# Gated state-space mixer, cross-attention and top-two mixture of experts

A Trainium2 kernel in raw Bass, and a series of changes to it. Each change is traced through the code, then its result is given.

Three phases run over sequences of 256 rows: `mixer_phase` writes `x1`, `attention_phase` reads it and writes `x2`, and `experts_phase` turns `x2` into `out`. In each phase every engine has its own list of stages, and `run_steps` runs that list once per step with a lag per stage, so one step works on several items at once. Buffers that live across items are often doubled and indexed by `b.par` or `u.par`. Within a phase, order between engines, and between dependent instructions on one engine (the tensor engine's matmuls apart), comes from semaphores, most of whose target values `count` computes from the item or unit number. `wait_apart` places its waits on the vector engine and then writes a spare word with `dve.memset(spare, 0.0)` before the statistics and top-k instructions that follow.

## The inputs

The reference program's inputs, by name, type and shape:

~~~text
x: float32 [32, 256, 256]
ctx_1024: float32 [32, 77, 256]
L0_attn_in_proj_w: float32 [1160, 256]
L0_attn_conv_w: float32 [512, 4]
L0_attn_conv_b: float32 [512]
L0_attn_A_log: float32 [8]
L0_attn_D_param: float32 [8]
L0_attn_dt_bias: float32 [8]
L0_attn_norm_w: float32 [512]
L0_attn_out_proj_w: float32 [256, 512]
L0_xattn_Wq: float32 [1024, 256]
L0_xattn_bq: float32 [1024]
L0_xattn_Wk: float32 [1024, 256]
L0_xattn_bk: float32 [1024]
L0_xattn_Wv: float32 [1024, 256]
L0_xattn_bv: float32 [1024]
L0_xattn_Wo: float32 [256, 1024]
L0_xattn_bo: float32 [256]
L0_ffn_gate_w: float32 [256, 8]
L0_ffn_w1: float32 [8, 256, 512]
L0_ffn_b1: float32 [8, 512]
L0_ffn_w2: float32 [8, 512, 256]
L0_ffn_b2: float32 [8, 256]
L0_ffn_ln_g: float32 [8, 256]
L0_ffn_ln_b: float32 [8, 256]
~~~

## The kernel

This version passes the check below. Parts that the changes do not touch are left out, as marked.

~~~python
from contextlib import ExitStack
import numpy as np
import concourse.bass as bass
from concourse import mybir
ALU = mybir.AluOpType
ACT = mybir.ActivationFunctionType
AX = mybir.AxisListType
F32 = mybir.dt.float32
F32R = mybir.dt.float32r
U32 = mybir.dt.uint32
P = 128
D = 256
L = 256
KD = D // P
NT = L // P
PEEL = 4
class Item:
    def __init__(self, half, par):
        self.half, self.par = half, par
    def ago(self, n):
        return Item(self.half + (self.par - n) // 2, (self.par - n) % 2)
    def known(self):
        return isinstance(self.half, int)
    def value(self):
        return 2 * self.half + self.par
    def before(self, n):
        return self.known() and self.value() < n
    def count(self, per, done):
        return self.half * (2 * per) + (self.par * per + done)
def run_steps(eng, n, stages, spare=0):
    last = max(lag for _, lag in stages)
    def peeled(s):
        for stage, lag in stages:
            if 0 <= s - lag < n:
                stage(Item(*divmod(s - lag, 2)))
    for s in range(PEEL):
        peeled(s)
    with eng.Fori(PEEL // 2, (n - spare) // 2) as pair:
        for par in (0, 1):
            for stage, lag in stages:
                stage(Item(pair, par).ago(lag))
    for s in range(n - spare, n + last):
        peeled(s)
def wait_apart(dve, spare, *waits):
    for semaphore, value in waits:
        dve.wait_ge(semaphore, value)
    dve.memset(spare, 0.0)
# ... lines 48 to 52 left out
def mixer_phase(nc, n_seq, xT, x, x1, w_in, w_out, norm_w, conv_w, conv_b, A_log, D_param, dt_bias, masks):
    H, N_STATE, D_CONV, DI = 8, 64, 4, 512
    HD = DI // H
    MI = DI // P
    C_Z, C_X, C_BC, C_DT = 0, DI, 2 * DI, 2 * DI + 4 * N_STATE
    W_IN = C_DT + H
    RMS_EPS, LN_EPS = 1e-6, 1e-5
    with ExitStack() as ctx:
        def sb(name, shape, dt=F32):
            return ctx.enter_context(nc.sbuf_tensor("a_" + name, shape, dt))
        def sem(name):
            return ctx.enter_context(nc.semaphore("a_" + name))
# ... lines 65 to 123 left out
        p01 = ctx.enter_context(nc.psum_tensor("a_p01", [P, 2, 512], F32))
        p23 = ctx.enter_context(nc.psum_tensor("a_p23", [P, 2, 512], F32))
        p45 = ctx.enter_context(nc.psum_tensor("a_p45", [P, 2, 512], F32))
        p6 = ctx.enter_context(nc.psum_tensor("a_p6", [P, 512], F32))
        p7 = ctx.enter_context(nc.psum_tensor("a_p7", [P, 512], F32))
# ... lines 129 to 152 left out
        N_LOADS = 9
        block = ctx.enter_context(nc.Block())
        @block.sync
        def _(sp):
            sp.dma_start(w_stage[:, :, :], w_in.rearrange("(k p) n -> p k n", p=P)).then_inc(s_load, 16)
            sp.dma_start(wo_stage[:, :, :], w_out.rearrange("(k p) n -> p k n", p=P)).then_inc(s_load, 16)
            sp.dma_start(nw[:, :], norm_w).then_inc(s_load, 16)
            sp.dma_start(cw[:, :, :], conv_w).then_inc(s_load, 16)
            sp.dma_start(cb[:, :], conv_b).then_inc(s_load, 16)
            sp.dma_start(a_neg[:, :], A_log.partition_broadcast(P)).then_inc(s_load, 16)
            sp.dma_start(d_b[:, :], D_param.partition_broadcast(P)).then_inc(s_load, 16)
            sp.dma_start(dtb[:, :], dt_bias.partition_broadcast(P)).then_inc(s_load, 16)
            sp.dma_start(mk[:, :, :], masks).then_inc(s_load, 16)
            def load_xT(b):
                if not b.before(2):
                    sp.wait_ge(s_xhi, b.ago(2).count(1, 1))
                    sp.wait_ge(s_xlo, b.ago(2).count(1, 1))
                    sp.wait_ge(s_small, b.ago(2).count(1, 1))
                sp.dma_start(xT_f[:, b.par, :, :], xT[:, :, bass.ds(b.value() * L, L)]).then_inc(s_xT_in[b.par], 16)
            def load_x(b):
                if not b.before(2):
                    sp.wait_ge(s_res, b.ago(2).count(NT, NT))
                sp.dma_start(x_f[:, b.par, :, :], x[bass.ds(b.value() * L, L), :].rearrange("(c p) d -> p c d", p=P)
                             ).then_inc(s_x_in[b.par], 16)
            def store(b):
                sp.wait_ge(s_x1, b.count(NT, NT))
                sp.dma_start(x1[bass.ds(b.value() * L, L), :].rearrange("(c p) d -> p c d", p=P), x1_t[:, b.par, :, :]
                             ).then_inc(s_x1_out[b.par], 16)
            def load_xT_ahead(b):
                if b.value() + 2 < n_seq if b.known() else True:
                    load_xT(b.ago(-2))
            load_xT(Item(0, 0))
            load_xT(Item(0, 1))
            run_steps(sp, n_seq, [(store, 3), (load_xT_ahead, 0), (load_x, 0)], spare=2)
            for par in (0, 1):
                sp.wait_ge(s_x1_out[par], 16 * (n_seq // 2))
        @block.tensor
        def _(pe):
            pe.wait_ge(s_wprep, 3)
            pe.wait_ge(s_load, 16 * N_LOADS)
            def pair(hi, lo, *at):
                return hi[at], lo[at]
# ... lines 195 to 218 left out
            def in_bc(b):
# ... lines 220 to 228 left out
                last.then_inc(s_bc, 1)
            def step_size(b):
                if not b.before(2):
                    pe.wait_ge(s_or, b.ago(2).count(1, 1))
# ... lines 233 to 238 left out
                last.then_inc(s_small, 1)
            def scores(b):
                if b.known() and b.value() == n_seq - 1:
                    pe.wait_ge(s_or, b.ago(1).count(1, 1))
# ... lines 243 to 248 left out
                pe.matmul(ps_rc[:, H:2 * H], after, l_dt[:, b.par, 0:H], start=True, stop=True).then_inc(s_g, 1)
            def decay(c):
                def run(b):
                    if c == 0:
                        pe.wait_ge(s_lm, b.count(1, 1))
                        if not b.before(1):
                            pe.wait_ge(s_ylo, b.ago(1).count(1, 1))
                    else:
                        pe.wait_ge(s_exp, b.count(NT, 1))
                    for j in range(2):
                        last = pe.matmul(p23[:, j, :], after,
                                         lm[:, c, 4 * j:4 * j + 4, :].rearrange("p h t -> p (h t)"),
                                         start=True, stop=True)
                    last.then_inc(s_E, 1)
                return run
            def turn_x(b):
                pe.wait_ge(s_sx, b.count(1, 1))
                if b.known() and b.value() == n_seq - 1:
# ... lines 267 to 273 left out
            def mix(b):
                if b.known() and b.value() == n_seq - 1:
                    pe.wait_ge(s_t1, b.ago(1).count(NT, NT))
                else:
                    pe.wait_ge(s_tap, b.ago(-1).count(1, 1))
                pe.wait_ge(s_xt, b.count(1, 1))
                for c in range(NT):
# ... lines 281 to 285 left out
            def mix_off(b):
                pe.wait_ge(s_cx, b.count(1, 1))
                pe.wait_ge(s_rc, b.count(1, 1))
                pe.matmul(p7[:, :], g_m[:, 1, :], cx[:, :], start=True, stop=True).then_inc(s_off, 1)
            def turn_y(b):
                pe.wait_ge(s_y, b.count(NT, NT))
                pe.wait_ge(s_exp, b.count(NT, NT))
# ... lines 293 to 296 left out
            def out(b):
                if b.before(1):
                    pe.wait_ge(s_wout, MI + 2)
                pe.wait_ge(s_ylo, b.count(1, 1))
                if b.known() and b.value() >= n_seq - 2:
                    pe.wait_ge(s_res, b.ago(1).count(NT, NT))
                else:
                    pe.wait_ge(s_bcc, b.ago(-2).count(1, 1))
                for c in range(NT):
                    for m in range(MI):
                        last = split3(pe, ps_out[:, c, :], pair(yT_hi, yT_lo, slice(None), m, slice(P * c, P * c + P)),
                                      pair(wo_hi, wo_lo, slice(None), m), m == 0, m == MI - 1)
                last.then_inc(s_out, 1)
            run_steps(pe, n_seq, [
                (in_x, 0), (in_z, 0), (turn_y, 2), (in_bc, 0), (step_size, 0), (scores, 1), (decay(0), 1), (turn_x, 1),
                (decay(1), 1), (out, 2), (mix, 1), (mix_off, 1)])
        @block.scalar
        def _(act):
            act.wait_ge(s_load, 16 * N_LOADS)
            act.activation(a_neg[:, :], a_neg[:, :], ACT.Exp).then_inc(s_aexp, 1)
            def take_xc(b):
                act.wait_ge(s_xc, b.count(1, 1))
                if b.before(1):
                    act.wait_ge(s_pow, 2)
                else:
                    act.wait_ge(s_conv, b.ago(1).count(12, 12))
                    act.wait_ge(s_sx, b.ago(1).count(1, 1))
                act.activation(xc_pad[:, :, D_CONV - 1:], ps_xc, ACT.Copy).then_inc(s_pad, 1)
                for m in range(MI):
                    last = act.activation(conv[:, m, :], ps_xc[:, m, :], ACT.Identity,
                                          bias=cb[:, m:m + 1], scale=cw[:, m, D_CONV - 1:D_CONV])
                last.then_inc(s_tap, 1)
            def squares(b):
                for c in range(NT):
                    act.wait_ge(s_y, b.count(NT, c + 1))
# ... lines 332 to 337 left out
                    act.activation(sq[:, :], y[:, b.par, c, :], ACT.Square, accum_out=ss[:, b.par, c:c + 1]
                                   ).then_inc(s_sq, 1)
            def tanh_z(b):
                act.wait_ge(s_z, b.count(1, 1))
                if not b.before(1):
                    act.wait_ge(s_zs, b.ago(1).count(1, 1))
                act.activation(z_t[:, :, :], p45[:, :, :], ACT.Tanh, scale=0.5).then_inc(s_zt, 1)
            def y_high(b):
                act.wait_ge(s_yT, b.count(1, 1))
                if not b.before(1):
                    act.wait_ge(s_out, b.ago(1).count(1, 1))
                act.activation(yT_hi[:, :, :], ps_yT, ACT.Copy).then_inc(s_yhi, 1)
            def take_bc(b):
                act.wait_ge(s_bc, b.count(1, 1))
                if not b.before(2):
                    act.wait_ge(s_g, b.ago(2).count(1, 1))
                act.activation(bc[:, b.par, :, :], ps_bc[0:N_STATE, :, :], ACT.Copy).then_inc(s_bcc, 1)
            def exp_rc(b):
                act.wait_ge(s_g, b.count(1, 1))
                act.wait_ge(s_gm, b.count(1, 1))
# ... lines 358 to 360 left out
                act.activation(rc[:, :], ps_rc, ACT.Exp).then_inc(s_rc, 1)
            def exp_decay(c):
                def run(b):
                    act.wait_ge(s_E, b.count(NT, c + 1))
                    if not b.before(1):
                        act.wait_ge(s_mt, b.ago(1).count(NT, c + 1))
                    act.activation(e_x[:, c, :, :].rearrange("p h t -> p (h t)"),
                                   p23[:, :, :].rearrange("p b t -> p (b t)"), ACT.Exp).then_inc(s_exp, 1)
                return run
# ... lines 370 to 376 left out
            def tanh_conv(b):
                act.wait_ge(s_conv, b.count(12, 12))
                if not b.before(1):
                    act.wait_ge(s_sx, b.ago(1).count(1, 1))
                act.activation(conv_t[:, :, :], conv[:, :, :], ACT.Tanh, scale=0.5).then_inc(s_ct, 1)
            def softplus(b):
                act.wait_ge(s_na, b.count(1, 1))
                act.activation(v_ex[:, :], v_na[:, :], ACT.Exp).then_inc(s_dex, 1)
                act.wait_ge(s_dex, b.count(1, 1))
                if not b.before(1):
                    act.wait_ge(s_sp, b.ago(1).count(1, 1))
                act.activation(v_ln[:, :], v_ex[:, :], ACT.Ln, bias=1.0).then_inc(s_dln, 1)
            run_steps(act, n_seq, [
                (take_xc, 0), (squares, 2), (tanh_z, 0), (y_high, 2), (take_bc, 0), (exp_rc, 1), (exp_decay(0), 1),
                (take_x, 1), (exp_decay(1), 1), (tanh_conv, 0), (softplus, 0)])
        @block.vector
        def _(dve):
            dve.memset(xc_pad[:, :, :], 0.0).then_inc(s_pow, 1)
            dve.memset(pow_half[:, :], -0.5).then_inc(s_pow, 1)
            dve.memset(rms_eps[:, :], 16 * DI * RMS_EPS).then_inc(s_pow, 1)
            dve.memset(ln_eps[:, :], LN_EPS).then_inc(s_pow, 1)
            dve.wait_ge(s_load, 16 * N_LOADS)
            for hi, lo, src in ((w_hi, w_lo, w_stage[:, :, 0:C_DT]),):
                dve.tensor_copy(hi[:, :, :], src).then_inc(s_wprep, 1)
                dve.wait_ge(s_wprep, 1)
                dve.tensor_tensor(lo[:, :, :], src, hi[:, :, :].bitcast(F32), ALU.subtract).then_inc(s_wprep, 1)
            dve.wait_ge(s_aexp, 1)
            dve.tensor_scalar(a_neg[:, :], a_neg[:, :], -1.0, None, ALU.mult).then_inc(s_wprep, 1)
            def prep_out():
                for m in range(MI):
                    dve.tensor_scalar(wo_stage[:, m, :], wo_stage[:, m, :], nw[:, m:m + 1], DI ** 0.5,
                                      ALU.mult, ALU.mult).then_inc(s_wout, 1)
                dve.wait_ge(s_wout, MI)
                dve.tensor_copy(wo_hi[:, :, :], wo_stage[:, :, :]).then_inc(s_wout, 1)
                dve.wait_ge(s_wout, MI + 1)
                dve.tensor_tensor(wo_lo[:, :, :], wo_stage[:, :, :], wo_hi[:, :, :].bitcast(F32), ALU.subtract
                                  ).then_inc(s_wout, 1)
            def x_high(b):
                dve.wait_ge(s_xT_in[b.par], b.half * 16 + 16)
                if not b.before(2):
                    dve.wait_ge(s_bc, b.ago(2).count(1, 1))
                dve.tensor_copy(xT_hi[:, b.par, :, :], xT_f[:, b.par, :, :]).then_inc(s_xhi, 1)
            def taps(b):
                dve.wait_ge(s_tap, b.count(1, 1))
                for k in range(D_CONV - 1):
                    for m in range(MI):
                        if k:
                            dve.wait_ge(s_conv, b.count(12, 4 * (k - 1) + m + 1))
                        dve.scalar_tensor_tensor(out=conv[:, m, :], in0=xc_pad[:, m, k:k + L], scalar=cw[:, m, k:k + 1],
                                                 in1=conv[:, m, :], op0=ALU.mult, op1=ALU.add).then_inc(s_conv, 1)
            def gate(b):
                dve.wait_ge(s_zt, b.count(1, 1))
                if not b.before(2):
                    dve.wait_ge(s_y, b.ago(2).count(NT, NT))
                dve.scalar_tensor_tensor(out=zs[:, b.par, :, :], in0=z_t[:, :, :], scalar=1.0, in1=p45[:, :, :],
                                         op0=ALU.add, op1=ALU.mult).then_inc(s_zs, 1)
            def y_low(b):
                dve.wait_ge(s_yhi, b.count(1, 1))
                dve.tensor_tensor(yT_lo[:, :, :], ps_yT, yT_hi[:, :, :].bitcast(F32), ALU.subtract).then_inc(s_ylo, 1)
            def bias_dt(b):
                dve.wait_ge(s_small, b.count(1, 1))
                if not b.before(1):
                    dve.wait_ge(s_g, b.ago(1).count(1, 1))
                    dve.wait_ge(s_sp, b.ago(1).count(1, 1))
                dve.tensor_tensor(v_dt[:, :].rearrange("p (c h) -> p c h", c=NT),
                                  ps_dt.rearrange("p (c h) -> p c h", c=NT),
                                  dtb[:, :].unsqueeze(1).to_broadcast([P, NT, H]), ALU.add).then_inc(s_v, 1)
                dve.wait_ge(s_v, b.count(1, 1))
                if not b.before(1):
                    dve.wait_ge(s_dex, b.ago(1).count(1, 1))
                dve.scalar_tensor_tensor(out=v_na[:, :], in0=v_dt[:, :], scalar=-1.0, in1=v_dt[:, :],
                                         op0=ALU.mult, op1=ALU.min).then_inc(s_na, 1)
            def mask_g(b):
                dve.wait_ge(s_g, b.count(1, 1))
                if not b.before(1):
                    dve.wait_ge(s_off, b.ago(1).count(1, 1))
                dve.tensor_copy(g_m[:, 1, :], ps_g[:, 1, :])
                dve.tensor_tensor(g_m[:, 0:3:2, :], ps_g[:, 0:3:2, :], upto.unsqueeze(1).to_broadcast([P, 2, P]),
                                  ALU.mult).then_inc(s_gm, 1)
            def weigh(c):
                def run(b):
                    dve.wait_ge(s_exp, b.count(NT, c + 1))
                    dve.wait_ge(s_gm, b.count(1, 1))
                    if not b.before(1):
                        dve.wait_ge(s_Y, b.ago(1).count(NT, c + 1))
                    dve.tensor_tensor(mt[:, c, :, :], e_x[:, c, :, :],
                                      g_m[:, 2 * c, :].unsqueeze(1).to_broadcast([P, H, P]), ALU.mult
                                      ).then_inc(s_mt, 1)
                return run
            def silu_conv(b):
# ... lines 467 to 469 left out
                dve.scalar_tensor_tensor(out=sx[:, b.par, :, :], in0=conv_t[:, :, :], scalar=1.0, in1=conv[:, :, :],
                                         op0=ALU.add, op1=ALU.mult).then_inc(s_sx, 1)
            def log_decay(b):
                dve.wait_ge(s_dln, b.count(1, 1))
                dve.scalar_tensor_tensor(out=v_sp[:, :], in0=v_dt[:, :], scalar=0.0, in1=v_ln[:, :],
                                         op0=ALU.max, op1=ALU.add).then_inc(s_sp, 1)
                dve.wait_ge(s_sp, b.count(1, 1))
                if not b.before(2):
                    dve.wait_ge(s_lm, b.ago(2).count(1, 1))
                    dve.wait_ge(s_g, b.ago(2).count(1, 1))
                dve.tensor_tensor(l_dt[:, b.par, :].rearrange("p (c h) -> p c h", c=NT),
                                  v_sp[:, :].rearrange("p (c h) -> p c h", c=NT),
                                  a_neg[:, :].unsqueeze(1).to_broadcast([P, NT, H]), ALU.mult).then_inc(s_l, 1)
            def residual(b):
                dve.wait_ge(s_out, b.count(1, 1))
                dve.wait_ge(s_ri, b.count(1, 1))
                dve.wait_ge(s_x_in[b.par], b.half * 16 + 16)
                if not b.before(1):
                    dve.wait_ge(s_x1, b.ago(1).count(NT, NT))
                for c in range(NT):
                    dve.scalar_tensor_tensor(out=res[:, c, :], in0=ps_out[:, c, :], scalar=rinv[:, b.par, c:c + 1],
                                             in1=x_f[:, b.par, c, :], op0=ALU.mult, op1=ALU.add).then_inc(s_res, 1)
                for c in range(NT):
                    dve.wait_ge(s_res, b.count(NT, c + 1))
                    dve.bn_stats(st[:, c, :], res[:, c, :]).then_inc(s_st, 1)
                free = [] if b.before(1) else [(s_ve, b.ago(1).count(1, 1))]
                wait_apart(dve, spare[0:1, :], (s_st, b.count(NT, NT)), *free)
                for c in range(NT):
                    dve.bn_aggr(mv[:, c, :], st[:, c, :]).then_inc(s_mv, 1)
            def normalise(b):
                dve.wait_ge(s_rs, b.count(1, 1))
                if not b.before(2):
                    dve.wait_ge(s_x1_out[b.par], b.half * 16)
                for c in range(NT):
                    dve.tensor_scalar(x1_t[:, b.par, c, :], res[:, c, :], mv[:, c, 0:1], rstd[:, c:c + 1],
                                      ALU.subtract, ALU.mult).then_inc(s_x1, 1)
            def add_d(b):
                dve.wait_ge(s_xd, b.count(1, 1))
                for c in range(NT):
                    dve.wait_ge(s_Y, b.count(NT, c + 1))
                    if not b.before(1):
                        dve.wait_ge(s_y, b.ago(1).count(NT, NT))
                    dve.tensor_tensor(t1[:, c, :], p01[:, c, :], xd[:, c, :], ALU.add).then_inc(s_t1, 1)
                dve.wait_ge(s_off, b.count(1, 1))
                dve.wait_ge(s_rc, b.count(1, 1))
                if not b.before(1):
                    dve.wait_ge(s_t2, b.ago(1).count(1, 1))
                dve.tensor_tensor(off_r[:, :].rearrange("p (h d) -> p h d", h=H),
                                  p7[:, :].rearrange("p (h d) -> p h d", h=H),
                                  rc[:, 0:H].unsqueeze(2).to_broadcast([P, H, HD]), ALU.mult).then_inc(s_or, 1)
            x_high(Item(0, 0))
            def x_high_next(b):
                if not (b.known() and b.value() + 1 >= n_seq):
                    x_high(b.ago(-1))
            def prep_once(b):
                if b.before(1):
                    prep_out()
            run_steps(dve, n_seq, [
                (prep_once, 0), (x_high_next, 0), (taps, 0), (gate, 0), (y_low, 2), (bias_dt, 0), (mask_g, 1),
                (weigh(0), 1), (weigh(1), 1), (silu_conv, 0), (log_decay, 0), (normalise, 3), (residual, 2),
                (add_d, 1)], spare=2)
        @block.gpsimd
        def _(pool):
            def x_low(b):
                pool.wait_ge(s_xhi, b.count(1, 1))
                if not b.before(2):
                    pool.wait_ge(s_bc, b.ago(2).count(1, 1))
                pool.tensor_tensor(xT_lo[:, b.par, :, :], xT_f[:, b.par, :, :], xT_hi[:, b.par, :, :].bitcast(F32),
                                   ALU.subtract).then_inc(s_xlo, 1)
            def scale_x(b):
                pool.wait_ge(s_xt, b.count(1, 1))
# ... lines 541 to 543 left out
                pool.tensor_tensor(cx[:, :].rearrange("p (h d) -> p h d", h=H),
                                   x_t[:, 0, :].rearrange("p (h d) -> p h d", h=H),
                                   rc[:, H:2 * H].unsqueeze(2).to_broadcast([P, H, HD]), ALU.mult).then_inc(s_cx, 1)
                if not b.before(1):
                    pool.wait_ge(s_t1, b.ago(1).count(NT, NT))
# ... lines 549 to 562 left out
            def join(b):
# ... lines 564 to 567 left out
                pool.wait_ge(s_zs, b.count(1, 1))
                pool.tensor_tensor(y[:, b.par, 0, :], t1[:, 0, :], zs[:, b.par, 0, :], ALU.mult).then_inc(s_y, 1)
                pool.wait_ge(s_or, b.count(1, 1))
                if not b.before(1):
                    pool.wait_ge(s_y, b.ago(1).count(NT, NT))
                pool.tensor_tensor(t2[:, :], t1[:, 1, :], off_r[:, :], ALU.add).then_inc(s_t2, 1)
                pool.wait_ge(s_t2, b.count(1, 1))
                pool.tensor_tensor(y[:, b.par, 1, :], t2[:, :], zs[:, b.par, 1, :], ALU.mult).then_inc(s_y, 1)
            def inv_rms(b):
                pool.wait_ge(s_sq, b.count(NT, NT))
                if not b.before(1):
                    pool.wait_ge(s_ri, b.ago(1).count(1, 1))
                pool.tensor_tensor(ms[:, :], ss[:, b.par, :], rms_eps[:, :], ALU.add).then_inc(s_ms, 1)
                pool.wait_ge(s_ms, b.count(1, 1))
                if not b.before(2):
                    pool.wait_ge(s_res, b.ago(2).count(NT, NT))
                pool.tensor_tensor(rinv[:, b.par, :], ms[:, :], pow_half[:, 0:NT], ALU.pow).then_inc(s_ri, 1)
            def inv_std(b):
                pool.wait_ge(s_mv, b.count(NT, NT))
                if not b.before(1):
                    pool.wait_ge(s_rs, b.ago(1).count(1, 1))
                pool.tensor_tensor(ve[:, :], mv[:, :, 1], ln_eps[:, :], ALU.add).then_inc(s_ve, 1)
                pool.wait_ge(s_ve, b.count(1, 1))
                if not b.before(1):
                    pool.wait_ge(s_x1, b.ago(1).count(NT, NT))
# ... lines 593 to 601 left out
class Unit:
    PER = 8
    def __init__(self, item, v):
        self.item, self.v, self.par = item, v, v % 2
    def ago(self, n):
        back = -((self.v - n) // self.PER)
        return Unit(self.item.ago(back), (self.v - n) % self.PER)
    def before(self, n):
        return self.item.known() and self.item.value() * self.PER + self.v < n
    def count(self, per, done):
        return self.item.count(self.PER * per, self.v * per + done)
# ... lines 613 to 617 left out
            def run(b, stage=stage, w=(v - ulag) % Unit.PER):
                stage(Unit(b, w))
# ... lines 620 to 622 left out
def attention_phase(nc, n_seq, x1, ctxT, x2, wq, bq, wk, bk, wv, bv, wo, bo, masks):
    LK, H, HD = 77, 16, 64
    DH = H * HD
    MH = DH // P
    G = 4
    GM = G * HD // P
    LN_EPS = 1e-5
    with ExitStack() as ctx:
        def sb(name, shape, dt=F32):
            return ctx.enter_context(nc.sbuf_tensor("b_" + name, shape, dt))
        def sem(name):
            return ctx.enter_context(nc.semaphore("b_" + name))
# ... lines 635 to 676 left out
        ps_s = [ctx.enter_context(nc.psum_tensor(f"b_ps_s{i}", [P, 512], F32)) for i in range(2)]
        ps_qk = ctx.enter_context(nc.psum_tensor("b_ps_qk", [P, 512], F32))
        ps_x = ctx.enter_context(nc.psum_tensor("b_ps_x", [P, 512], F32))
        ps_pT = ctx.enter_context(nc.psum_tensor("b_ps_pT", [P, 512], F32))
        ps_o = ctx.enter_context(nc.psum_tensor("b_ps_o", [P, 512], F32))
        ps_oT = ctx.enter_context(nc.psum_tensor("b_ps_oT", [P, 512], F32))
        ps_out = ctx.enter_context(nc.psum_tensor("b_ps_out", [P, 512], F32))
# ... lines 684 to 715 left out
            def rows(a, b):
                return a[bass.ds(b.value() * L, L), :].rearrange("(c p) d -> p c d", p=P)
# ... lines 718 to 946 left out
            def normalise(u):
                if u.v % 4 != 3:
                    return
                b, j = u.item, u.v // 4
                dve.wait_ge(s_rs, b.count(NT, j + 1))
                if not b.before(2):
                    dve.wait_ge(s_x2_out[b.par], b.half * 16)
                dve.tensor_scalar(x2_t[:, b.par, j, :], res[:, j, :], mv[:, j, 0:1], rstd[:, j:j + 1],
                                  ALU.subtract, ALU.mult).then_inc(s_x2, 1)
# ... lines 956 to 960 left out
        def _(pool):
            pool.wait_ge(s_c, 16 * 6)
            pool.wait_ge(s_zero, 4)
            def c_low(b):
                pool.wait_ge(s_chi, b.count(1, 1))
                if not b.before(2):
                    pool.wait_ge(s_v, b.ago(2).count(2, 2))
                pool.tensor_tensor(c_lo[:, b.par, :, :], c_f[:, b.par, :, :], c_hi[:, b.par, :, :].bitcast(F32),
                                   ALU.subtract).then_inc(s_clo, 1)
            def add_bo(b):
                pool.wait_ge(s_xr_in[b.par], b.half * 16 + 16)
                if not b.before(2):
                    pool.wait_ge(s_res, b.ago(2).count(NT, NT))
                pool.tensor_tensor(xrb[:, b.par, :, :], xr[:, b.par, :, :],
                                   bo_b[:, :].unsqueeze(1).to_broadcast([P, NT, D]), ALU.add).then_inc(s_xrb, 1)
            def inv_std(u):
                if u.v % 4 != 3:
                    return
                b, j = u.item, u.v // 4
                pool.wait_ge(s_mv, b.count(NT, j + 1))
                pool.tensor_tensor(ve[:, j:j + 1], mv[:, j, 1:2], ln_eps[:, :], ALU.add).then_inc(s_ve, 1)
                pool.wait_ge(s_ve, b.count(NT, j + 1))
                if not b.before(1):
                    pool.wait_ge(s_x2, b.ago(1).count(NT, j + 1))
                pool.tensor_tensor(rstd[:, j:j + 1], ve[:, j:j + 1], pow_half[:, :], ALU.pow).then_inc(s_rs, 1)
            run_steps(pool, n_seq, by_unit([(inv_std, 4, 2)], {5: [(c_low, 0), (add_bo, 1)]}))
def experts_phase(nc, n_seq, x2, out, gate_w, w1, b1, w2, b2, ln_g, ln_b, masks):
    E, F = 8, 512
    MF = F // P
    LN_E, LN_EPS = 1e-6, 1e-5
    assert E == Unit.PER
    with ExitStack() as ctx:
        def sb(name, shape, dt=F32):
            return ctx.enter_context(nc.sbuf_tensor("c_" + name, shape, dt))
        def sem(name):
            return ctx.enter_context(nc.semaphore("c_" + name))
# ... lines 997 to 1044 left out
        ps_h = [ctx.enter_context(nc.psum_tensor(f"c_ps_h{i}", [P, 2, 512], F32)) for i in range(2)]
        ps_o = [ctx.enter_context(nc.psum_tensor(f"c_ps_o{i}", [P, 512], F32)) for i in range(2)]
        ps_x = ctx.enter_context(nc.psum_tensor("c_ps_x", [P, 512], F32))
        ps_g = ctx.enter_context(nc.psum_tensor("c_ps_g", [P, 512], F32))
# ... lines 1049 to 1062 left out
        def rows(a, b):
            return a[bass.ds(b.value() * L, L), :].rearrange("(c p) d -> p c d", p=P)
        @block.sync
        def _(sp):
            sp.dma_start(ident[:, :], masks[:, 2, :]).then_inc(s_c, 16)
            sp.dma_start(gw[:, :, :], gate_w.rearrange("(k p) e -> p k e", p=P)).then_inc(s_c, 16)
            sp.dma_start(xa[:, 0, :, :], rows(x2, Item(0, 0))).then_inc(s_xa_in[0], 16)
            sp.dma_start(b1_c[:, :, :], b1).then_inc(s_c, 16)
            sp.dma_start(lnb[:, :], ln_b).then_inc(s_c, 16)
            sp.dma_start(b2_b[:, :, :], b2.partition_broadcast(P)).then_inc(s_c, 16)
            sp.dma_start(g_b[:, :, :], ln_g.partition_broadcast(P)).then_inc(s_c, 16)
            for e in range(E):
                for j, (w, s_split) in enumerate(((w1, s_wh), (w2, s_wl))):
                    if e >= 1:
                        sp.wait_ge(s_split, 2 * e)
                    k = KD if j == 0 else MF
                    sp.dma_start(stage[:, j, :].rearrange("p (k n) -> p k n", k=k),
                                 w[e].rearrange("(k p) n -> p k n", p=P)).then_inc(s_w[j], 16)
            def load(b):
                if not b.before(2):
                    sp.wait_ge(s_xb, b.ago(2).count(E, E))
                sp.dma_start(xa[:, b.par, :, :], rows(x2, b)).then_inc(s_xa_in[b.par], 16)
            def load_ahead(b):
                if not (b.known() and b.value() + 1 >= n_seq):
                    load(b.ago(-1))
            def store(b):
                sp.wait_ge(s_fo, b.count(NT, NT))
                sp.dma_start(rows(out, b), o_t[:, :, :]).then_inc(s_o_out, 16)
            run_steps(sp, n_seq, [(load_ahead, 1), (store, 2)])
            sp.wait_ge(s_o_out, 16 * n_seq)
        @block.tensor
        def _(pe):
            pe.wait_ge(s_c, 16 * 6)
            def turn_x(b):
                pe.wait_ge(s_xa_in[b.par], b.half * 16 + 16)
                if not b.before(1):
# ... lines 1099 to 1103 left out
                last.then_inc(s_x, 1)
            def gate(b):
                pe.wait_ge(s_xf, b.count(1, 1))
                if not b.before(1):
# ... lines 1108 to 1155 left out
        def _(act):
            act.wait_ge(s_c, 16 * 6)
            def x_full(b):
                act.wait_ge(s_x, b.count(1, 1))
                if not b.before(1):
                    act.wait_ge(s_g, b.ago(1).count(1, 1))
                    act.wait_ge(s_xlo, b.ago(1).count(1, 1))
                    act.wait_ge(s_xhi, b.ago(1).count(1, 1))
                act.activation(xT_f[:, :, :].rearrange("p k t -> p (k t)"), ps_x[:, :], ACT.Copy).then_inc(s_xf, 1)
            def exp_gap(b):
                act.wait_ge(s_gap, b.count(1, 1))
                if not b.before(1):
                    act.wait_ge(s_w2, b.ago(1).count(1, 1))
                act.activation(e2[:, :], gap[:, :], ACT.Exp).then_inc(s_e2, 1)
            def copy_w(b):
                act.wait_ge(s_wt, b.count(1, 1))
                if not b.before(1):
                    act.wait_ge(s_wb, b.ago(1).count(1, 1))
                act.activation(wET[:, :], ps_g[0:E, 0:L], ACT.Copy).then_inc(s_wtc, 1)
            def gelu(u):
                act.wait_ge(s_h, u.count(1, 1))
                if not u.before(1):
                    act.wait_ge(s_hlo, u.ago(1).count(1, 1))
                    act.wait_ge(s_hhi, u.ago(1).count(1, 1))
                for m in range(MF):
                    last = act.activation(hid[:, L * m:L * m + L],
                                          ps_h[u.par][:, m // 2, L * (m % 2):L * (m % 2) + L], ACT.Gelu,
                                          bias=b1_c[:, u.v, m:m + 1])
                last.then_inc(s_gelu, 1)
            def h_high(u):
                act.wait_ge(s_gelu, u.count(1, 1))
                if not u.before(2):
                    act.wait_ge(s_o, u.ago(2).count(1, 1))
                act.activation(h_hi[:, u.par, :], hid[:, :], ACT.Copy).then_inc(s_hhi, 1)
            run_steps(act, n_seq, by_unit([(gelu, 0, 1), (h_high, 0, 1)],
                                          {0: [(x_full, 0)], 3: [(exp_gap, 0)], 5: [(copy_w, 0)]}))
        @block.vector
        def _(dve):
# ... lines 1194 to 1212 left out
            def route(b):
# ... lines 1214 to 1217 left out
                dve.tensor_copy(sg[:, :, :].rearrange("p c e -> p (c e)"), ps_g[:, 0:NT * E]).then_inc(s_sg, 1)
                wait_apart(dve, spare[0:1, :], (s_sg, b.count(1, 1)))
                for c in range(NT):
                    dve.max(top[:, c, :], sg[:, c, :]).then_inc(s_top, 1)
                free = [] if b.before(1) else [(s_if, b.ago(1).count(1, 1))]
                wait_apart(dve, spare[0:1, :], (s_top, b.count(NT, NT)), *free)
                for c in range(NT):
                    dve.max_index(idx[:, c, :], top[:, c, :], sg[:, c, :]).then_inc(s_idx, 1)
# ... lines 1226 to 1232 left out
            def weights(b):
                dve.wait_ge(s_e2, b.count(1, 1))
                dve.tensor_scalar(e2p[:, :], e2[:, :], 1.0, None, ALU.add).then_inc(s_p1, 1)
                dve.wait_ge(s_p1, b.count(1, 1))
                if not b.before(1):
                    dve.wait_ge(s_pick, b.ago(1).count(2 * NT, 2 * NT))
                dve.reciprocal(wt[:, :, 0], e2p[:, :]).then_inc(s_r, 1)
                dve.wait_ge(s_r, b.count(1, 1))
                dve.tensor_tensor(wt[:, :, 1], e2[:, :], wt[:, :, 0], ALU.mult).then_inc(s_w2, 1)
                dve.wait_ge(s_if, b.count(1, 1))
                dve.wait_ge(s_w2, b.count(1, 1))
                if not b.before(1):
                    dve.wait_ge(s_wE, b.ago(1).count(1, 1))
                for c in range(NT):
                    for n in range(2):
                        dve.tensor_scalar(pick[:, c, n, :], iota_e[:, :], idx_f[:, c, n:n + 1], wt[:, c, n:n + 1],
                                          ALU.is_equal, ALU.mult).then_inc(s_pick, 1)
                dve.wait_ge(s_pick, b.count(2 * NT, 2 * NT))
                if not b.before(2):
                    dve.wait_ge(s_sc, b.ago(2).count(E, E))
                    dve.wait_ge(s_wt, b.ago(2).count(1, 1))
                dve.tensor_tensor(wE[:, b.par, :, :], pick[:, :, 0, :], pick[:, :, 1, :], ALU.add).then_inc(s_wE, 1)
            def start_acc(b):
                dve.wait_ge(s_wb, b.count(1, 1))
# ... lines 1257 to 1266 left out
                                  ).then_inc(s_hlo, 1)
            def centre(u):
                dve.wait_ge(s_o, u.count(1, 1))
                dve.wait_ge(s_xb, u.count(1, 1))
                if not u.before(1):
                    dve.wait_ge(s_t, u.ago(1).count(NT, NT))
                for c in range(NT):
                    dve.tensor_tensor(yy[:, c, :], ps_o[u.par][:, D * c:D * c + D], xb[:, u.par, c, :], ALU.add
                                      ).then_inc(s_y, 1)
                for c in range(NT):
                    dve.wait_ge(s_y, u.count(NT, c + 1))
                    dve.bn_stats(st[:, c, :], yy[:, c, :]).then_inc(s_st, 1)
                free = [] if u.before(2) else [(s_ve, u.ago(2).count(1, 1))]
                wait_apart(dve, spare[0:1, :], (s_st, u.count(NT, NT)), *free)
                for c in range(NT):
                    dve.bn_aggr(mv[:, u.par, c, :], st[:, c, :]).then_inc(s_mv, 1)
                if not u.before(2):
                    dve.wait_ge(s_acc, u.ago(2).count(NT, NT))
                for c in range(NT):
                    dve.wait_ge(s_mv, u.count(NT, c + 1))
                    dve.scalar_tensor_tensor(out=tt[:, u.par, c, :], in0=yy[:, c, :], scalar=mv[:, u.par, c, 0:1],
                                             in1=g_b[:, u.v, :], op0=ALU.subtract, op1=ALU.mult).then_inc(s_t, 1)
            def add_up(u):
                b = u.item
                dve.wait_ge(s_sc, u.count(1, 1))
                if u.v == 0:
                    dve.wait_ge(s_a0, b.count(NT, NT))
                for c in range(NT):
                    if u.v:
                        dve.wait_ge(s_acc, u.ago(1).count(NT, c + 1))
                    dve.scalar_tensor_tensor(out=acc[:, b.par, c, :], in0=tt[:, u.par, c, :],
                                             scalar=sc[:, u.par, c:c + 1], in1=acc[:, b.par, c, :],
                                             op0=ALU.mult, op1=ALU.add).then_inc(s_acc, 1)
            def finish(b):
                dve.wait_ge(s_acc, b.count(E * NT, E * NT))
                for c in range(NT):
                    dve.bn_stats(fst[:, c, :], acc[:, b.par, c, :]).then_inc(s_fst, 1)
                free = [] if b.before(1) else [(s_fve, b.ago(1).count(1, 1))]
                wait_apart(dve, spare[0:1, :], (s_fst, b.count(NT, NT)), *free)
                for c in range(NT):
                    dve.bn_aggr(fmv[:, c, :], fst[:, c, :]).then_inc(s_fmv, 1)
            def normalise(b):
                dve.wait_ge(s_frs, b.count(1, 1))
                if not b.before(1):
                    dve.wait_ge(s_o_out, b.count(16, 0))
                for c in range(NT):
                    dve.tensor_scalar(o_t[:, c, :], acc[:, b.par, c, :], fmv[:, c, 0:1], frs[:, c:c + 1],
                                      ALU.subtract, ALU.mult).then_inc(s_fo, 1)
            run_steps(dve, n_seq, by_unit([(h_low, 0, 1), (centre, 1, 1), (add_up, 2, 1)],
                                          {1: [(x_high, 0), (finish, 2)], 2: [(route, 0), (normalise, 2)],
                                           4: [(weights, 0)], 6: [(start_acc, 0)]}))
        @block.gpsimd
        def _(pool):
# ... lines 1320 to 1330 left out
            def add_b2(u):
# ... lines 1332 to 1336 left out
                pool.tensor_tensor(xb[:, u.par, :, :], xa[:, b.par, :, :],
                                   b2_b[:, u.v, :].unsqueeze(1).to_broadcast([P, NT, D]), ALU.add).then_inc(s_xb, 1)
            def scale(u):
                b = u.item
                pool.wait_ge(s_mv, u.count(NT, NT))
                pool.wait_ge(s_wE, b.count(1, 1))
                if not u.before(1):
                    pool.wait_ge(s_rs, u.ago(1).count(1, 1))
                pool.tensor_tensor(ve[:, :], mv[:, u.par, :, 1], ln_e_eps[:, :], ALU.add).then_inc(s_ve, 1)
                pool.wait_ge(s_ve, u.count(1, 1))
                if not u.before(1):
                    pool.wait_ge(s_sc, u.ago(1).count(1, 1))
                pool.tensor_tensor(rs[:, :], ve[:, :], pow_half[:, :], ALU.pow).then_inc(s_rs, 1)
                pool.wait_ge(s_rs, u.count(1, 1))
                if not u.before(2):
                    pool.wait_ge(s_acc, u.ago(2).count(NT, NT))
                pool.tensor_tensor(sc[:, u.par, :], rs[:, :], wE[:, b.par, :, u.v], ALU.mult).then_inc(s_sc, 1)
            def inv_std(b):
                pool.wait_ge(s_fmv, b.count(NT, NT))
                if not b.before(1):
                    pool.wait_ge(s_frs, b.ago(1).count(1, 1))
                pool.tensor_tensor(fve[:, :], fmv[:, :, 1], ln_eps[:, :], ALU.add).then_inc(s_fve, 1)
                pool.wait_ge(s_fve, b.count(1, 1))
                if not b.before(1):
                    pool.wait_ge(s_fo, b.ago(1).count(NT, NT))
                pool.tensor_tensor(frs[:, :], fve[:, :], pow_half[:, :], ALU.pow).then_inc(s_frs, 1)
            run_steps(pool, n_seq, by_unit([(add_b2, 0, 1), (scale, 1, 1)], {1: [(x_low, 0), (inv_std, 2)]}))
def program(nc, n_seq, xT, x, ctxT, a_w_in, a_w_out, a_norm_w, a_conv_w, a_conv_b, a_A_log, a_D_param, a_dt_bias,
            b_wq, b_bq, b_wk, b_bk, b_wv, b_bv, b_wo, b_bo, c_gate_w, c_w1, c_b1, c_w2, c_b2, c_ln_g, c_ln_b,
            masks, out):
    x1 = nc.dram_tensor("x1_scratch", [n_seq * L, D], F32).ap()
    x2 = nc.dram_tensor("x2_scratch", [n_seq * L, D], F32).ap()
# ... lines 1369 to 1375 left out
    def turned(m):
        return c(m.reshape(-1, KD, P).transpose(2, 1, 0))
# ... lines 1378 to 1397 left out
def kernel(**inputs):
# ... lines 1399 to 1403 left out
    aps = {k: nc.dram_tensor(f"in_{k}", v.shape, mybir.dt.from_np(v.dtype), kind="ExternalInput").ap()
           for k, v in arrays.items()}
    out = nc.dram_tensor("out_0", (shape[0] * shape[1], shape[2]), F32, kind="ExternalOutput").ap()
# ... lines 1407 to 1410 left out
~~~

## The check

Each version is built for the chip and then run in the instruction-level simulator with its race detector on. The run must end, and the outputs must be finite and agree with the reference within bounds. A version can fail by a data race (a PSUM bank conflict among them), a semaphore race, a deadlock, NaN or inf, wrong values, a read of memory that it has not written, or a refusal by the build. The simulator fills memory that was never written with NaN and refuses most reads of bytes that still belong to an earlier tile.

## Change 1, to the kernel above

~~~diff
--- before.py
+++ after.py
@@ -387,7 +387,7 @@
                     act.wait_ge(s_sp, b.ago(1).count(1, 1))
                 act.activation(v_ln[:, :], v_ex[:, :], ACT.Ln, bias=1.0).then_inc(s_dln, 1)
             run_steps(act, n_seq, [
-                (take_xc, 0), (squares, 2), (tanh_z, 0), (y_high, 2), (take_bc, 0), (exp_rc, 1), (exp_decay(0), 1),
+                (take_xc, 0), (squares, 2), (y_high, 2), (tanh_z, 0), (take_bc, 0), (exp_rc, 1), (exp_decay(0), 1),
                 (take_x, 1), (exp_decay(1), 1), (tanh_conv, 0), (softplus, 0)])
         @block.vector
         def _(dve):
@@ -416,14 +416,18 @@
                 if not b.before(2):
                     dve.wait_ge(s_bc, b.ago(2).count(1, 1))
                 dve.tensor_copy(xT_hi[:, b.par, :, :], xT_f[:, b.par, :, :]).then_inc(s_xhi, 1)
-            def taps(b):
-                dve.wait_ge(s_tap, b.count(1, 1))
-                for k in range(D_CONV - 1):
-                    for m in range(MI):
-                        if k:
-                            dve.wait_ge(s_conv, b.count(12, 4 * (k - 1) + m + 1))
-                        dve.scalar_tensor_tensor(out=conv[:, m, :], in0=xc_pad[:, m, k:k + L], scalar=cw[:, m, k:k + 1],
-                                                 in1=conv[:, m, :], op0=ALU.mult, op1=ALU.add).then_inc(s_conv, 1)
+            def taps(first, end):
+                def run(b):
+                    if first == 0:
+                        dve.wait_ge(s_tap, b.count(1, 1))
+                    for k in range(first, end):
+                        for m in range(MI):
+                            if k:
+                                dve.wait_ge(s_conv, b.count(12, 4 * (k - 1) + m + 1))
+                            dve.scalar_tensor_tensor(out=conv[:, m, :], in0=xc_pad[:, m, k:k + L],
+                                                     scalar=cw[:, m, k:k + 1], in1=conv[:, m, :],
+                                                     op0=ALU.mult, op1=ALU.add).then_inc(s_conv, 1)
+                return run
             def gate(b):
                 dve.wait_ge(s_zt, b.count(1, 1))
                 if not b.before(2):
@@ -525,7 +529,7 @@
                 if b.before(1):
                     prep_out()
             run_steps(dve, n_seq, [
-                (prep_once, 0), (x_high_next, 0), (taps, 0), (gate, 0), (y_low, 2), (bias_dt, 0), (mask_g, 1),
+                (prep_once, 0), (x_high_next, 0), (taps(0, 2), 0), (y_low, 2), (taps(2, 3), 0), (gate, 0), (bias_dt, 0), (mask_g, 1),
                 (weigh(0), 1), (weigh(1), 1), (silu_conv, 0), (log_decay, 0), (normalise, 3), (residual, 2),
                 (add_d, 1)], spare=2)
         @block.gpsimd
~~~

In the mixer, `y_high` moves ahead of `tanh_z` on the scalar engine, and `taps` is split in two so that `y_low` runs before its last tap and before `gate`. Two things are to be checked: whether `s_yT` and `s_yhi` can be raised without the current item's `tanh_z` or `gate`, and whether `taps(2, 3)` adds to each `conv[:, m, :]` only after its second tap has landed.

In step s both moved stages work on item s - 2. `y_high` waits for `s_yT` of that item and for `s_out` of item s - 3, whose `out` stood in the previous step. `turn_y` opens with waits for `s_y` and `s_exp` of item s - 2. `squares`, ahead of `y_high` in the list, has waited for both `s_y` counts, and `exp_decay(1)` raised that `s_exp` in step s - 1. Ahead of `turn_y` stand `in_x` and `in_z`, whose results `take_xc` and `tanh_z` wait for, so in a kernel that ends neither can need this item's `tanh_z`, nor `gate`, which waits for `s_zt`. `y_low` adds only `s_yhi`. No link asks for `s_zt`, `s_zs` or the last tap's `s_conv` of item s, so no circle closes.

`s_conv` rises 12 per item: 1 to 4 for k = 0, 5 to 8 for k = 1, 9 to 12 for k = 2. In `taps(2, 3)` the value `4 * (k - 1) + m + 1` is 5 + m, the increment of block m's own second tap. The Trainium skill's page on PSUM calls the vector queue strict FIFO, so `s_tap`, waited for in `taps(0, 2)`, covers the later part too. Each sum builds in order.

Verdict: it passes the check.

Result: the version passed the check.

## Change 2, to the kernel above

~~~diff
--- before.py
+++ after.py
@@ -492,9 +492,9 @@
                 for c in range(NT):
                     dve.wait_ge(s_res, b.count(NT, c + 1))
                     dve.bn_stats(st[:, c, :], res[:, c, :]).then_inc(s_st, 1)
-                free = [] if b.before(1) else [(s_ve, b.ago(1).count(1, 1))]
-                wait_apart(dve, spare[0:1, :], (s_st, b.count(NT, NT)), *free)
-                for c in range(NT):
+                for c in range(NT):
+                    free = [] if c or b.before(1) else [(s_ve, b.ago(1).count(1, 1))]
+                    wait_apart(dve, spare[0:1, :], (s_st, b.count(NT, c + 1)), *free)
                     dve.bn_aggr(mv[:, c, :], st[:, c, :]).then_inc(s_mv, 1)
             def normalise(b):
                 dve.wait_ge(s_rs, b.count(1, 1))
@@ -1081,6 +1081,7 @@
             def load(b):
                 if not b.before(2):
                     sp.wait_ge(s_xb, b.ago(2).count(E, E))
+                    sp.wait_ge(s_acc, b.ago(2).count(E * NT, NT))
                 sp.dma_start(xa[:, b.par, :, :], rows(x2, b)).then_inc(s_xa_in[b.par], 16)
             def load_ahead(b):
                 if not (b.known() and b.value() + 1 >= n_seq):
@@ -1276,9 +1277,9 @@
                 for c in range(NT):
                     dve.wait_ge(s_y, u.count(NT, c + 1))
                     dve.bn_stats(st[:, c, :], yy[:, c, :]).then_inc(s_st, 1)
-                free = [] if u.before(2) else [(s_ve, u.ago(2).count(1, 1))]
-                wait_apart(dve, spare[0:1, :], (s_st, u.count(NT, NT)), *free)
-                for c in range(NT):
+                for c in range(NT):
+                    free = [] if c or u.before(2) else [(s_ve, u.ago(2).count(1, 1))]
+                    wait_apart(dve, spare[0:1, :], (s_st, u.count(NT, c + 1)), *free)
                     dve.bn_aggr(mv[:, u.par, c, :], st[:, c, :]).then_inc(s_mv, 1)
                 if not u.before(2):
                     dve.wait_ge(s_acc, u.ago(2).count(NT, NT))
@@ -1301,9 +1302,9 @@
                 dve.wait_ge(s_acc, b.count(E * NT, E * NT))
                 for c in range(NT):
                     dve.bn_stats(fst[:, c, :], acc[:, b.par, c, :]).then_inc(s_fst, 1)
-                free = [] if b.before(1) else [(s_fve, b.ago(1).count(1, 1))]
-                wait_apart(dve, spare[0:1, :], (s_fst, b.count(NT, NT)), *free)
-                for c in range(NT):
+                for c in range(NT):
+                    free = [] if c or b.before(1) else [(s_fve, b.ago(1).count(1, 1))]
+                    wait_apart(dve, spare[0:1, :], (s_fst, b.count(NT, c + 1)), *free)
                     dve.bn_aggr(fmv[:, c, :], fst[:, c, :]).then_inc(s_fmv, 1)
             def normalise(b):
                 dve.wait_ge(s_frs, b.count(1, 1))
~~~

In `residual`, `centre` and `finish`, each `bn_aggr` gets its own `wait_apart` on its own statistics count, and `load` in the experts phase also waits on `s_acc`. Two things are to be checked: whether successive `memset` writes to `spare[0:1, :]` are ordered with only a `bn_aggr` between them, and whether the `s_ve` or `s_fve` wait at `c == 0` protects every column of `mv` and `fmv`.

`wait_apart` ends in `dve.memset(spare, 0.0)`, which carries no `then_inc`. For item 0 `residual` now queues two `bn_stats`, raising `s_st` to 1 and 2, then a `memset` waiting for 1, `bn_aggr` for c = 0, and a second `memset` of `spare[0:1, :]` waiting for 2. The count 2 comes from the second `bn_stats`, issued ahead of the first `memset`, so it says nothing about that write. The `bn_aggr` between them raises only `s_mv`, for which the second `memset` does not wait. The two writes are unordered.

The variances in both columns are safe. For the variances, `inv_std` reads `mv[:, :, 1]` or `fmv[:, :, 1]`, and `scale` reads `mv[:, u.par, :, 1]`, whole in one instruction that raises `s_ve` or `s_fve`, and the wait at c == 0 stands ahead of both `bn_aggr`.

`centre` and `finish` repeat the fault, but they stand in the experts phase, behind the mixer phase in the vector queue, so `residual` is met first. Both writes store 0.0 and a chip would not be harmed; the race detector still rejects the version.

Verdict: it fails with a data race.

Result: the version failed with a data race.

~~~text
RaceCondition: Single-core race (core 0)
WRITE(a_spare) without proper synchronization with prior op WRITE(a_spare) which is DVE instruction #88, but this WRITE is only synchronized with DVE instructions through #87.
Prior Instruction I-1592 : DVE Memset wait:S[a_st]>=1 out=[dt.float32@a_spare_set:[[1, 1], [1, 1]]] mode=Const constant=0 
Current Instruction I-1595 : DVE Memset wait:S[a_st]>=2 out=[dt.float32@a_spare_set:[[1, 1], [1, 1]]] mode=Const constant=0 
~~~

## Change 3, to the kernel above

~~~diff
--- before.py
+++ after.py
@@ -1081,6 +1081,7 @@
             def load(b):
                 if not b.before(2):
                     sp.wait_ge(s_xb, b.ago(2).count(E, E))
+                    sp.wait_ge(s_acc, b.ago(2).count(E * NT, NT))
                 sp.dma_start(xa[:, b.par, :, :], rows(x2, b)).then_inc(s_xa_in[b.par], 16)
             def load_ahead(b):
                 if not (b.known() and b.value() + 1 >= n_seq):
@@ -1276,9 +1277,9 @@
                 for c in range(NT):
                     dve.wait_ge(s_y, u.count(NT, c + 1))
                     dve.bn_stats(st[:, c, :], yy[:, c, :]).then_inc(s_st, 1)
-                free = [] if u.before(2) else [(s_ve, u.ago(2).count(1, 1))]
-                wait_apart(dve, spare[0:1, :], (s_st, u.count(NT, NT)), *free)
-                for c in range(NT):
+                for c in range(NT):
+                    free = [] if c or u.before(2) else [(s_ve, u.ago(2).count(1, 1))]
+                    wait_apart(dve, spare[0:1, :], (s_st, u.count(NT, c + 1)), *free)
                     dve.bn_aggr(mv[:, u.par, c, :], st[:, c, :]).then_inc(s_mv, 1)
                 if not u.before(2):
                     dve.wait_ge(s_acc, u.ago(2).count(NT, NT))
@@ -1301,9 +1302,9 @@
                 dve.wait_ge(s_acc, b.count(E * NT, E * NT))
                 for c in range(NT):
                     dve.bn_stats(fst[:, c, :], acc[:, b.par, c, :]).then_inc(s_fst, 1)
-                free = [] if b.before(1) else [(s_fve, b.ago(1).count(1, 1))]
-                wait_apart(dve, spare[0:1, :], (s_fst, b.count(NT, NT)), *free)
-                for c in range(NT):
+                for c in range(NT):
+                    free = [] if c or b.before(1) else [(s_fve, b.ago(1).count(1, 1))]
+                    wait_apart(dve, spare[0:1, :], (s_fst, b.count(NT, c + 1)), *free)
                     dve.bn_aggr(fmv[:, c, :], fst[:, c, :]).then_inc(s_fmv, 1)
             def normalise(b):
                 dve.wait_ge(s_frs, b.count(1, 1))
~~~

In `centre` and `finish` of the experts phase, each `bn_aggr` gets its own `wait_apart`, and `load` also waits for `s_acc` of two items earlier. Two things are to be checked: whether the two `memset` writes to `spare[0:1, :]` in one call are ordered when the second waits only on `s_st` or `s_fst`, and whether the `s_acc` count in `load` is reached without needing that load.

In `centre` for unit 0 the vector queue now holds `bn_stats` for c = 0 and c = 1, which bring `s_st` to 1 and 2, then a `memset` of `spare[0:1, :]` behind `s_st` at 1, one `bn_aggr`, and another `memset` of the same region behind `s_st` at 2. The increment to 2 belongs to a `bn_stats` queued before the first `memset`. That `memset` raises nothing, and the `bn_aggr` after it raises `s_mv`, which the second `memset` ignores. No semaphore joins the two writes, so they race.

`load` asks for 16(b - 2) + 2 of `s_acc`. `add_up` raises 2 per unit, so this is unit 0 of item b - 2, whose printed waits, `s_sc` and `s_a0`, name that same item. The count does not need item b's load.

`finish` has the same pair on `s_fst`, but it first waits for 16 `s_acc` increments, which follow eight passes of `centre`. The stored value is 0.0 both times, so a chip would lose nothing; the check still counts a data race.

Verdict: it fails with a data race.

Result: the version failed with a data race.

~~~text
RaceCondition: Single-core race (core 0)
WRITE(c_spare) without proper synchronization with prior op WRITE(c_spare) which is DVE instruction #3093, but this WRITE is only synchronized with DVE instructions through #3092.
Prior Instruction I-10054 : DVE Memset wait:S[c_st]>=1 out=[dt.float32@c_spare_set:[[1, 1], [1, 1]]] mode=Const constant=0 
Current Instruction I-10057 : DVE Memset wait:S[c_st]>=2 out=[dt.float32@c_spare_set:[[1, 1], [1, 1]]] mode=Const constant=0 
~~~

## Change 4, to the kernel above

~~~diff
--- before.py
+++ after.py
@@ -1276,9 +1276,9 @@
                 for c in range(NT):
                     dve.wait_ge(s_y, u.count(NT, c + 1))
                     dve.bn_stats(st[:, c, :], yy[:, c, :]).then_inc(s_st, 1)
-                free = [] if u.before(2) else [(s_ve, u.ago(2).count(1, 1))]
-                wait_apart(dve, spare[0:1, :], (s_st, u.count(NT, NT)), *free)
-                for c in range(NT):
+                for c in range(NT):
+                    free = [] if c or u.before(2) else [(s_ve, u.ago(2).count(1, 1))]
+                    wait_apart(dve, spare[0:1, :], (s_st, u.count(NT, c + 1)), *free)
                     dve.bn_aggr(mv[:, u.par, c, :], st[:, c, :]).then_inc(s_mv, 1)
                 if not u.before(2):
                     dve.wait_ge(s_acc, u.ago(2).count(NT, NT))
~~~

In `centre` of the experts phase, the single `wait_apart` before both `bn_aggr` calls becomes one per `c`, waiting for `s_st` at `c + 1`, with the `s_ve` wait kept at `c == 0`. Two things are to be checked: whether the second `memset` of `spare[0:1, :]` is ordered after the first, and whether the one `s_ve` wait covers the overwriting of both columns of `mv[:, u.par, :, :]`.

The loop over c now calls `wait_apart` twice per unit, and each call writes `spare[0:1, :]` with a `memset` that has no `then_inc`. For unit 0 the waits are `s_st` at 1 and at 2. Both values are produced by the two `bn_stats` of the loop above, which precede the first `memset` in the queue. Between the two writes stands only `bn_aggr` for c = 0, which raises `s_mv`; the second `memset` has no wait on it. The Trainium skill's page on VectorE says that the drain between operations is not a data-visibility fence, and no semaphore orders the second write after the first.

The variances in both `mv` columns are covered. `scale` reads `mv[:, u.par, :, 1]` in one instruction and raises `s_ve` once per unit. The wait for unit u - 2, which shares `u.par`, stands at c == 0 ahead of both `bn_aggr`.

The fault is confined to `spare`: both writes store 0.0, so a chip would not be harmed, but under the race detector this is a write-write race at the first unit.

Verdict: it fails with a data race.

Result: the version failed with a data race.

~~~text
RaceCondition: Single-core race (core 0)
WRITE(c_spare) without proper synchronization with prior op WRITE(c_spare) which is DVE instruction #3093, but this WRITE is only synchronized with DVE instructions through #3092.
Prior Instruction I-10044 : DVE Memset wait:S[c_st]>=1 out=[dt.float32@c_spare_set:[[1, 1], [1, 1]]] mode=Const constant=0 
Current Instruction I-10047 : DVE Memset wait:S[c_st]>=2 out=[dt.float32@c_spare_set:[[1, 1], [1, 1]]] mode=Const constant=0 
~~~
